# Graph-attention layers with multi-head attention and feed-forward, over sixteen graphs

A Trainium2 kernel in raw Bass, and a series of changes to it. Each change is traced through the code, then its result is given.

The kernel sends sixteen graphs of 512 nodes through a front half and a back half of attention and normalisation layers. Every engine walks the same merged list `order`, in which the front of graph `t + 1` is interleaved with the back of graph `t`; a prologue, a peeled `program(1, 0)`, a `Fori` loop and an epilogue (on sync also a peeled `program(B - 1, B - 2)` before the epilogue) cover all graphs. Each half owns a ring of three PSUM banks: the tensor engine waits on `drained` to claim a bank and increments `full`, and the scalar or vector engine empties the bank and increments `drained`. Attention logits live in `Z`, with two slots per half chosen by head parity. `Count.wait` turns a graph index and a count within the graph into a semaphore threshold, and inside a loop it skips a wait that an earlier wait in the same trip covers.

## The inputs

The reference program's inputs, by name, type and shape:

~~~text
x: float32 [16, 512, 256]
adj: int32 [512, 512]
L0_gnn_W: float32 [256, 128]
L0_gnn_a: float32 [2, 128, 1]
L1_gnn_Wq: float32 [256, 256]
L1_gnn_bq: float32 [256]
L1_gnn_Wk: float32 [256, 256]
L1_gnn_bk: float32 [256]
L1_gnn_Wv: float32 [256, 256]
L1_gnn_bv: float32 [256]
L1_gnn_Wo: float32 [256, 256]
L1_gnn_bo: float32 [256]
L2_gnn_W: float32 [256, 256]
L2_gnn_a_src: float32 [256]
L2_gnn_a_dst: float32 [256]
L3_gnn_W_heads: float32 [4, 256, 256]
L3_gnn_a_heads: float32 [4, 512]
L3_gnn_W_out: float32 [1024, 256]
L3_gnn_a_out: float32 [512]
L3_gnn_w1: float32 [256, 256]
L3_gnn_b1: float32 [256]
L3_gnn_w2: float32 [256, 256]
L3_gnn_b2: float32 [256]
L3_gnn_ln_gamma: float32 [256]
L3_gnn_ln_beta: float32 [256]
~~~

## The kernel

This version passes the check below. Parts that the changes do not touch are left out, as marked.

~~~python
from contextlib import ExitStack
import concourse.bass as bass
from concourse import mybir
F32 = mybir.dt.float32
F32R = mybir.dt.float32r
BF16 = mybir.dt.bfloat16
I32 = mybir.dt.int32
ALU = mybir.AluOpType
ACT = mybir.ActivationFunctionType
P = 128
B, N, D = 16, 512, 256
T = N // P
K = D // P
O0 = D // 2
H1 = 8
DH = D // H1
H3 = 4
BANK = 512
RING = 3
FAR = float(2 ** 60)
EPS = 1e-5
SCALE = float(DH) ** -0.5
SLOPE = {"L0": 0.2, "L2": 0.2, "L3": 0.01}
F_HEADS, B_HEADS = H1 + 2, H3 + 1
# ... lines 25 to 47 left out
def banks(half, stage, h):
    if stage in ("scores", "ptrans"):
        return T
    if stage in ("fcols", "fbc"):
        return 1
    if stage == "wh":
        return 1 if (half, h) == ("f", 0) else 2
    if stage == "attn":
        return (1 if h == 0 else 2 if h == 9 else 0) if half == "f" else 2
    if stage == "zbc":
        return 2 if half == "f" else 1
    return {"xpose": 2, "qk": 4, "v": 2, "oproj": 2, "w1": 2, "w2": 2}.get(stage, 0)
WEIGHT = {"xpose": 2, "fcols": 1, "bias": 1, "fbc": 4, "wh": 3, "exp": 3, "ptrans": 2, "attn": 3,
          "norm": 4, "qk": 6, "v": 3, "scores": 2.5, "zbc": 1.5, "oproj": 3, "w1": 3, "w2": 3, "affine": 2,
          "addh": 0, "xbo": 0, "xbeta": 0, "store": 0}
def merged(front, back):
    placed = []
    for half, stages in (("f", front), ("b", back)):
        total = sum(WEIGHT[s] for s, _ in stages)
        at = 0.0
        for n, (s, h) in enumerate(stages):
            placed.append((at / total, half, n, s, h))
            at += WEIGHT[s]
    return [(half, s, h) for _, half, _, s, h in sorted(placed)]
def first_jobs(half, stages):
    at, first = 0, {}
    for s, h in stages:
        if banks(half, s, h):
            first[s, h] = at
            at += banks(half, s, h)
    return first, at
class Count:
    def __init__(self, sem, per_graph):
        self.sem, self.per_graph = sem, per_graph
        self.met = {}
    def wait(self, eng, b, n, rider=None):
        if isinstance(b, int):
            if b * self.per_graph + n:
                eng.wait_ge(self.sem, b * self.per_graph + n)
            return
        if self.met.get((id(eng), id(b)), (-1, b))[0] >= n:
            return
        self.met[id(eng), id(b)] = n, b
        value = b * self.per_graph + n
        if rider is not None:
            eng.lower_val(value)
            eng.wait_ge(*rider)
        eng.wait_ge(self.sem, value)
class Ring:
    def __init__(self, ctx, nc, half, stages):
        self.first, self.jobs = first_jobs(half, stages)
        self.bank = [ctx.enter_context(nc.psum_tensor(f"{half}_ring{k}", [P, BANK], F32)) for k in range(RING)]
        uses = [(self.jobs - k + RING - 1) // RING for k in range(RING)]
        self.full = [Count(ctx.enter_context(nc.semaphore(f"{half}_full{k}")), uses[k]) for k in range(RING)]
        self.drained = [Count(ctx.enter_context(nc.semaphore(f"{half}_drained{k}")), uses[k]) for k in range(RING)]
    def job(self, stage, h, n=0):
        return self.first[stage, h] + n
    def ps(self, job):
        return self.bank[job % RING]
    def claim(self, pe, b, job):
        self.drained[job % RING].wait(pe, b, job // RING)
    def filled(self, ins, job):
        ins.then_inc(self.full[job % RING].sem, 1)
    def await_full(self, eng, b, job, rider=None):
        self.full[job % RING].wait(eng, b, job // RING + 1, rider)
    def taken(self, ins, job):
        ins.then_inc(self.drained[job % RING].sem, 1)
    def await_taken(self, eng, b, job, rider=None):
        self.drained[job % RING].wait(eng, b, job // RING + 1, rider)
def graph_layers(nc, x, adj, w, out):
    ctx = ExitStack()
    with ctx:
        def sb(name, shape, dt=F32):
            return ctx.enter_context(nc.sbuf_tensor(name, shape, dt))
        def sem(name):
            return ctx.enter_context(nc.semaphore(name))
# ... lines 124 to 126 left out
        heads_out = [ctx.enter_context(nc.psum_tensor(f"heads_out{k}", [P, BANK], F32)) for k in range(K)]
        W0 = sb("W0", [P, K, O0])
        WQ, WK, WV, WO = (sb(n, [P, K, D]) for n in ("WQ", "WK", "WV", "WO"))
# ... lines 130 to 133 left out
        WA = sb("WA", [P, 40])
# ... lines 135 to 155 left out
        Z = {h: sb(f"Z{h}", [P, 2, T, N]) for h in "fb"}
        FC = {h: sb(f"FC{h}", [P, T, 8]) for h in "fb"}
        G = {h: sb(f"G{h}", [P, 2, T]) for h in "fb"}
        NG = {h: sb(f"NG{h}", [P, 2, T]) for h in "fb"}
        NM = {h: sb(f"NM{h}", [P, 2, T]) for h in "fb"}
        ZS = {h: sb(f"ZS{h}", [P, 2, T]) for h in "fb"}
        RZ = {h: sb(f"RZ{h}", [P, 2, T]) for h in "fb"}
        zs1 = sb("zs1", [P, T, H1])
        rz1 = xtf[:, :, :].rearrange("p k (a d) -> p (k a) d", a=K)
        ST = {h: sb(f"ST{h}", [P, T, 6]) for h in "fb"}
        MV = {h: sb(f"MV{h}", [P, T, 2]) for h in "fb"}
        VE = {h: sb(f"VE{h}", [P, T]) for h in "fb"}
        RS = {h: sb(f"RS{h}", [P, T]) for h in "fb"}
# ... lines 169 to 191 left out
        def logit_steps(half, h):
            if half == "b":
                return 3 * h
            return 0 if h == 0 else 3 + (h - 1)
        def zbuf(half, h):
            return Z[half][:, h % 2]
        def pt(half, h):
            return ptf[:, h % 2] if half == "f" else ptb[:, :, :]
        def last_user(half, h):
            return (0, h - 2) if h >= 2 else (-1, F_HEADS - 2 + h)
        def await_zbuf(eng, half, b, h):
            back, before = last_user(half, h)
            if back and half == "b":
                normed["b"].wait(eng, b, 0)
                return
            if back and isinstance(b, int) and b == 0:
                return
            r = ring[half]
            r.await_full(eng, b + back, r.job("ptrans", before, T - 1))
        def additive(half, h):
            return half == "b" or h in (0, 9)
        def slope(half, h):
            return SLOPE["L3"] if half == "b" else SLOPE["L0"]
        def wa_of(half, h):
            if half == "f":
                return WA[:, 0:4].rearrange("p (k c) -> p k c", k=K) if h == 0 else \
                    WA[:, 4:8].rearrange("p (k c) -> p k c", k=K)
            return WA[:, 8:24].rearrange("p (k c) -> p k c", k=K) if h == 0 else \
                WA[:, 24:40].rearrange("p (k c) -> p k c", k=H3 * K)
        def fcol(half, h, which):
            c = 2 * h if half == "b" and h < H3 else 0
            return FC[half][:, :, c + which:c + which + 1]
        order = merged(front_stages(), back_stages())
        rider = (s_adj, 16)
        block = ctx.enter_context(nc.Block())
        def stages_of(b_front, b_back):
            for half, stage, h in order:
                b = b_front if half == "f" else b_back
                if b is not None:
                    yield half, stage, h, b
        @block.sync
        def _(sp):
            zf = Z["f"][:, :, :, :].rearrange("p a t n -> p (a t n)")
            zb = Z["b"][:, :, :, :].rearrange("p a t n -> p (a t n)")
            sp.dma_start(x_in[:, :, :], x[0]).then_inc(x_loaded.sem, 16)
            sp.dma_start(zb[:, 0:T * N].bitcast(I32), adj).then_inc(s_adj, 16)
            loads = [(A0, "a0"), (A2, "a2"), (A3, "a3"), (A4, "a4"), (zf[:, 0:256], "w0t"), (zf[:, 256:768], "w2t"),
                     (zf[:, T * N:2 * T * N], "w3t"), (zb[:, T * N:2 * T * N], "w4t"),
# ... lines 240 to 243 left out
            for dst, name in loads:
                dst = dst[(slice(None),) * len(dst.shape)]
                sp.dma_start(dst, w[name]).then_inc(s_w, 16)
            def one(a, b):
                return a[bass.ds(b, 1)].rearrange("o p t d -> (o p) t d")
            def program(b_front, b_back):
                for half, stage, h, b in stages_of(b_front, b_back):
                    if (half, stage) == ("f", "v"):
                        fr.await_taken(sp, b, fr.job("qk", 1, 3), rider)
                        for r in range(4):
                            rows = slice(DH * r, DH * (r + 1))
                            done = stacked[r].sem
                            for q in range(2):
                                sp.dma_start(stack[0:DH, :, q, r, :].bitcast(F32),
                                             parts[rows, :, 1 + q]).then_inc(done, 16)
                            for g, first in ((1, 1), (2, 0)):
                                src = parts[rows].rearrange("p m (a c) n -> p c (m a) n", c=2)
                                sp.dma_start(stack[DH * g:DH * (g + 1), :, :, r, :]
                                             .rearrange("p m q n -> p (m q) n").bitcast(F32),
                                             src[:, first]).then_inc(done, 16)
                    if (half, stage, h) == ("f", "norm", 0) and not (isinstance(b, int) and b == B - 1):
                        normed["f"].wait(sp, b, T, rider)
                        src = x[b + 1] if isinstance(b, int) else one(x, b + 1)
                        sp.dma_start(x_in[:, :, :], src).then_inc(x_loaded.sem, 16)
                    if (half, stage) == ("b", "store"):
                        normed["b"].wait(sp, b, 2 * T, rider)
                        dst = out[b] if isinstance(b, int) else one(out, b)
                        sp.dma_start(dst, ob[:, :, :]).then_inc(stored.sem, 16)
            program(0, None)
            program(1, 0)
            with sp.Fori(1, B - 2) as t:
                program(t + 1, t)
            program(B - 1, B - 2)
            program(None, B - 1)
            stored.wait(sp, B - 1, 16)
        @block.tensor
        def _(pe):
            pe.wait_ge(s_w, 16 * N_LOADS)
            pe.wait_ge(s_id, 3)
            zf = Z["f"][:, :, :, :].rearrange("p a t n -> p (a t n)")
            zb = Z["b"][:, :, :, :].rearrange("p a t n -> p (a t n)")
            w0t, w2t = zf[:, 0:256], zf[:, 256:768].rearrange("p (o f) -> p o f", o=K)
            w3t = zf[:, T * N:2 * T * N].rearrange("p (h o f) -> p h o f", h=H3, o=K)
            w4t = zb[:, T * N:2 * T * N].rearrange("p (o f) -> p o f", o=K)
            wa = heads_out[0]
            for k in range(K):
                fs = slice(k * P, (k + 1) * P)
                pe.matmul(wa[:, 2 * k:2 * k + 2], w0t[:, fs], A0[:, :], start=True, stop=True)
# ... lines 292 to 303 left out
            def turn(r, job, col, src):
                return pe.transpose(r.ps(job)[:, col:col + P], src, ident[:, :])
# ... lines 306 to 325 left out
            def input_ready(half, h, b):
                r = ring[half]
                if (half, h) == ("b", 4):
                    elu_done.wait(pe, b, H3)
                    return ht, H3 * K
                layer = {0: 0, 9: 2}.get(h, 1) if half == "f" else 0
                for k in range(K):
                    r.await_taken(pe, b, r.job("xpose", layer, k))
                return (xtf if half == "f" else xtb), K
# ... lines 335 to 346 left out
            def fbc(half, h, b):
                r = ring[half]
                r.await_taken(pe, b, r.job("fcols", 0 if half == "b" and h < H3 else h))
                job = r.job("fbc", h)
                r.claim(pe, b, job)
                for t in range(T):
                    last = turn(r, job, t * P, fcol(half, h, 1)[:, t, :].broadcast_to([P, P]))
                r.filled(last, job)
# ... lines 355 to 366 left out
                        else:
                            wt = W3[:, k, h, :] if h < H3 else W4[:, k, :]
                        last = pe.matmul(r.ps(job)[:, t % per * n:(t % per + 1) * n], src[:, k, t * P:(t + 1) * P], wt,
                                         start=k == 0, stop=k == tiles - 1)
                    if t % per == per - 1:
                        r.filled(last, job)
            def ptrans(half, h, b):
                r = ring[half]
                for t in range(T):
                    job = r.job("ptrans", h, t)
                    probs[half].wait(pe, b, T * h + t + 1)
                    r.claim(pe, b, job)
                    for j in range(T):
                        last = turn(r, job, j * P, zbuf(half, h)[:, t, j * P:(j + 1) * P])
                    r.filled(last, job)
            def turned_ready(half, h, b):
                r = ring[half]
                for t in range(T - RING, T):
                    r.await_taken(pe, b, r.job("ptrans", h, t))
            def attn(half, h, b):
                r = ring[half]
                turned_ready(half, h, b)
                if (half, h) == ("f", 0) or (half, h) == ("f", 9) or (half, h) == ("b", 4):
                    for n in range(banks(half, "wh", h)):
                        r.await_taken(pe, b, r.job("wh", h, n))
                    n = O0 if (half, h) == ("f", 0) else D
                    per = BANK // n
                    whs = whf if half == "f" else whb[:, 0]
                    for t in range(T):
                        job = r.job("attn", h, t // per)
                        if t % per == 0:
                            r.claim(pe, b, job)
                        for j in range(T):
                            last = pe.matmul(r.ps(job)[:, t % per * n:(t % per + 1) * n],
                                             pt(half, h)[:, j, t * P:(t + 1) * P], whs[:, j, 0:n],
                                             start=j == 0, stop=j == T - 1)
                        if t % per == per - 1:
                            r.filled(last, job)
                elif half == "f":
                    m, g = (h - 1) // 4, (h - 1) % 4
                    if h == 1:
                        for n in range(2):
                            r.await_taken(pe, b, r.job("v", 1, n))
                        o_ready.wait(pe, b, 0)
                    for j in range(T):
                        last = pe.matmul(heads_out[m][DH * g:DH * (g + 1), :], whf[:, j, DH * (h - 1):DH * h],
                                         pt(half, h)[:, j, :], start=j == 0, stop=j == T - 1)
                    last.then_inc(heads_done.sem, 1)
                else:
                    for n in range(2):
                        r.await_taken(pe, b, r.job("wh", h, n))
                    for k in range(K):
                        job = r.job("attn", h, k)
                        r.claim(pe, b, job)
                        for j in range(T):
                            last = pe.matmul(r.ps(job)[:, :], whb[:, h % 2, j, k * P:(k + 1) * P],
                                             pt(half, h)[:, j, :], start=j == 0, stop=j == T - 1)
                        r.filled(last, job)
# ... lines 425 to 441 left out
            def scores(h, b):
                m, g = (h - 1) // 4, (h - 1) % 4
                stacked[g].wait(pe, b, 64)
                for t in range(T):
                    job = fr.job("scores", h, t)
                    fr.claim(pe, b, job)
                    fr.filled(pe.matmul(fr.ps(job)[:, :], stack[0:3 * DH, m, 0, g, t * P:(t + 1) * P],
                                        stack[0:3 * DH, m, 1, g, :], start=True, stop=True), job)
            def project(r, stage, h, b, first, weights, src, ready):
                ready()
                for m in range(K):
                    job = r.job(stage, h, first + m)
                    r.claim(pe, b, job)
                    for k in range(K):
                        last = pe.matmul(r.ps(job)[:, :], weights[:, k, m * P:(m + 1) * P], src[:, k, :],
                                         start=k == 0, stop=k == K - 1)
                    r.filled(last, job)
            def project_nodes(r, stage, h, b, weights, src, ready):
                ready()
                for t in range(T):
                    job = r.job(stage, h, t // 2)
                    if t % 2 == 0:
                        r.claim(pe, b, job)
                    for k in range(K):
                        last = pe.matmul(r.ps(job)[:, t % 2 * D:(t % 2 + 1) * D], src[:, k, t * P:(t + 1) * P],
                                         weights[:, k, :], start=k == 0, stop=k == K - 1)
                    if t % 2 == 1:
                        r.filled(last, job)
            def program(b_front, b_back):
                for half, stage, h, b in stages_of(b_front, b_back):
                    if stage == "xpose":
                        xpose(half, h, b)
                    elif stage == "fcols":
                        fcols(half, h, b)
                    elif stage == "fbc":
                        fbc(half, h, b)
                    elif stage == "wh":
                        wh(half, h, b)
                    elif stage == "ptrans":
                        ptrans(half, h, b)
                    elif stage == "attn":
                        attn(half, h, b)
                    elif stage == "zbc":
                        zbc(half, h, b)
                    elif stage == "scores":
                        scores(h, b)
                    elif stage == "qk":
                        for i, weights in enumerate((WQ, WK)):
                            project(fr, "qk", 1, b, K * i, weights, xtf, lambda: input_ready("f", 1, b))
                    elif stage == "v":
                        project_nodes(fr, "v", 1, b, WV, xtf, lambda: None)
                    elif stage == "oproj":
                        project_nodes(fr, "oproj", 1, b, WO, xtf, lambda: o_ready.wait(pe, b, K))
                    elif stage == "w1":
                        project(bk, "w1", 4, b, 0, FF1, xtb,
                                lambda: [bk.await_taken(pe, b, bk.job("xpose", 4, k)) for k in range(K)])
                    elif stage == "w2":
                        project_nodes(bk, "w2", 4, b, FF2, ex[:, :].rearrange("p (k n) -> p k n", k=K),
                                      lambda: [bk.await_taken(pe, b, bk.job("w1", 4, k)) for k in range(K)])
            program(0, None)
            program(1, 0)
            with pe.Fori(1, B - 1) as t:
                program(t + 1, t)
            program(None, B - 1)
        def evac(eng, copy, me, half, stage, h, b):
            r = ring[half]
            def take(job, dst, src=None):
                r.await_full(eng, b, job)
                r.taken(copy(dst, r.ps(job)[:, :] if src is None else src), job)
            if stage == "xpose":
                xt = xtf if half == "f" else xtb
                for k in range(K):
                    if me == ("act", "dve")[k]:
                        take(r.job("xpose", h, k), xt[:, k, :])
            elif stage == "fcols" and me == "act":
                n = wa_of(half, h).shape[2]
                take(r.job("fcols", h), FC[half][:, :, 0:n],
                     r.ps(r.job("fcols", h))[:, 0:T * n].rearrange("p (t c) -> p t c", t=T))
            elif stage == "wh":
                whs = whf if half == "f" else whb[:, h % 2]
                if (half, h) == ("f", 0):
                    if me == "act":
                        job = r.job("wh", 0)
                        take(job, whs[:, :, 0:O0], r.ps(job)[:, :].rearrange("p (t n) -> p t n", t=T))
                else:
                    for n in range(2):
                        if me == ("act", "dve")[n]:
                            job = r.job("wh", h, n)
                            take(job, whs[:, 2 * n:2 * n + 2, :], r.ps(job)[:, :].rearrange("p (t n) -> p t n", t=2))
            elif stage == "ptrans":
                for t in range(T):
                    mine = "dve" if (half == "f" and 1 <= h <= H1 and t % 2) or (additive(half, h) and t == 3) else "act"
                    if me == mine:
                        if (half, h) == ("f", 1):
                            for g in range(4):
                                stacked[g].wait(eng, b, 64)
                        job = r.job("ptrans", h, t)
                        take(job, pt(half, h)[:, :, t * P:(t + 1) * P],
                             r.ps(job)[:, :].rearrange("p (j i) -> p j i", j=T))
        @block.scalar
        def _(act):
            act.wait_ge(s_wa, 1)
            act.activation(WA[:, :], heads_out[0][:, 0:40], ACT.Copy).then_inc(s_wa, 1)
            act.wait_ge(s_w, 16 * N_LOADS)
            def copy(dst, src):
                return act.activation(dst, src, ACT.Copy)
            def exp(half, h, b):
                logits[half].wait(act, b, logit_steps(half, h) + (3 if additive(half, h) else 1))
                z = zbuf(half, h)
                for t in range(T):
                    total = ZS[half][:, h % 2, t:t + 1] if additive(half, h) else zs1[:, t, h - 1:h]
                    act.activation(z[:, t, :], z[:, t, :], ACT.Exp, bias=NM[half][:, h % 2, t:t + 1],
                                   scale=1.0 if additive(half, h) else SCALE,
                                   accum_out=total).then_inc(probs[half].sem, 1)
            def program(b_front, b_back):
                for half, stage, h, b in stages_of(b_front, b_back):
                    r = ring[half]
                    evac(act, copy, "act", half, stage, h, b)
                    if stage == "exp":
                        exp(half, h, b)
                    elif stage == "qk":
                        for n in range(2 * K):
                            i, m = divmod(n, K)
                            job = r.job("qk", 1, n)
                            r.await_full(act, b, job)
                            act.activation(parts[:, m, 1 + i, :].bitcast(F32R), r.ps(job)[:, :], ACT.Identity,
                                           bias=BQK[:, i, m:m + 1]).then_inc(high_part.sem, 1)
                    elif (half, stage) == ("f", "zbc"):
                        for m in range(K):
                            job = r.job("zbc", 1, m)
                            r.await_full(act, b, job)
                            r.taken(copy(rzbf[:, m, :], r.ps(job)[:, :]), job)
                    elif (half, stage) == ("b", "zbc"):
                        job = r.job("zbc", h)
                        r.await_full(act, b, job)
                        r.taken(copy(rzbb[:, :], r.ps(job)[:, :]), job)
                    elif (half, stage) == ("b", "attn"):
                        for k in range(K):
                            r.await_taken(act, b, r.job("attn", h, k))
                        act.activation(ex[:, :], pre[:, :], ACT.Exp).then_inc(ex_done.sem, 1)
                    elif stage == "w1":
                        for m in range(K):
                            job = r.job("w1", 4, m)
                            r.await_full(act, b, job)
                            r.taken(act.activation(ex[:, m * N:(m + 1) * N], r.ps(job)[:, :], ACT.Relu,
                                                   bias=B1[:, m:m + 1]), job)
            program(0, None)
            program(1, 0)
            with act.Fori(1, B - 1) as t:
                program(t + 1, t)
            program(None, B - 1)
        @block.gpsimd
        def _(pool):
            pool.memset(ident[:, :], 0.0).then_inc(s_id, 1)
            pool.wait_ge(s_id, 1)
            pool.affine_select(out=ident[:, :], in_=ident[:, :], compare_op=ALU.not_equal, fill=1.0,
                               base=0, pattern=[[-1, P]], channel_multiplier=1).then_inc(s_id, 1)
            pool.memset(minus_half[:, :], -0.5).then_inc(s_id, 1)
            pool.wait_ge(s_id, 3)
            pool.wait_ge(s_wa, 1)
            pool.wait_ge(s_mask, 1)
            pool.wait_ge(s_w, 16 * N_LOADS)
            def row(v):
                return v[:, :].unsqueeze(1).broadcast_to([P, T, D])
            def program(b_front, b_back):
                for half, stage, h, b in stages_of(b_front, b_back):
                    r = ring[half]
                    if stage == "bias":
                        r.await_taken(pool, b, r.job("fcols", 0 if half == "b" and h < H3 else h))
                        await_zbuf(pool, half, b, h)
                        for t in range(T):
                            pool.tensor_tensor(zbuf(half, h)[:, t, :], mask[:, t, :],
                                               fcol(half, h, 0)[:, t, :].broadcast_to([P, N]),
                                               ALU.add).then_inc(biased[half].sem, 1)
                    elif stage == "addh":
                        r.await_taken(pool, b, r.job("wh", 0))
                        x_loaded.wait(pool, b, 16)
                        normed["f"].wait(pool, b, 0)
                        pool.tensor_tensor(yf[:, :, O0:D], x_in[:, :, O0:D], whf[:, :, 0:O0],
                                           ALU.add).then_inc(added["f"].sem, 1)
                    elif stage == "xbo":
                        normed["f"].wait(pool, b, T)
                        pool.tensor_tensor(yf[:, :, :], xf[:, :, :], row(BO), ALU.add).then_inc(added["f"].sem, 1)
                    elif stage == "xbeta":
                        normed["f"].wait(pool, b, 3 * T)
                        normed["b"].wait(pool, b, 0)
                        pool.tensor_tensor(xb[:, :, :], xf[:, :, :], row(BETA), ALU.add).then_inc(added["b"].sem, 1)
                    elif stage == "w2":
                        elu_done.wait(pool, b, B_HEADS)
                        pool.tensor_tensor(yb[:, :, :], ob[:, :, :], row(B2), ALU.add).then_inc(added["b"].sem, 1)
                    elif stage == "affine":
                        normed["b"].wait(pool, b, T)
                        pool.tensor_tensor(yb[:, :, :], ob[:, :, :], row(GAMMA), ALU.mult) \
                            .then_inc(added["b"].sem, 1)
                    elif stage == "norm":
                        n = h if half == "f" else h - 3
                        stats[half].wait(pool, b, 3 * n + 3)
                        pool.tensor_tensor(RS[half][:, :], VE[half][:, :], minus_half[:, :],
                                           ALU.pow).then_inc(rstd[half].sem, 1)
            program(0, None)
            program(1, 0)
            with pool.Fori(1, B - 1) as t:
                program(t + 1, t)
            program(None, B - 1)
        @block.vector
        def _(dve):
            dve.wait_ge(s_adj, 16)
            zb = Z["b"][:, :, :, :].rearrange("p a t n -> p (a t n)")
            dve.tensor_scalar(mask[:, :, :].rearrange("p t n -> p (t n)"), zb[:, 0:T * N].bitcast(I32), FAR, -FAR,
                              ALU.mult, ALU.add).then_inc(s_mask, 1)
            dve.wait_ge(s_mask, 1)
            dve.wait_ge(s_w, 16 * N_LOADS)
            dve.wait_ge(s_wa, 2)
            def copy(dst, src):
                return dve.tensor_copy(dst, src)
            def maxima(half, h, b):
                r = ring[half]
                z, g, ng, nm = zbuf(half, h), G[half][:, h % 2], NG[half][:, h % 2], NM[half][:, h % 2]
                step = logit_steps(half, h)
                if additive(half, h):
                    job = r.job("fbc", h)
                    r.await_full(dve, b, job, rider)
                    for t in range(T):
                        index = (0 if h == 0 else 1) if half == "f" else h
                        biased[half].wait(dve, b, T * index + t + 1, rider)
                        last = dve.tensor_tensor_reduce(z[:, t, :], r.ps(job)[:, :], z[:, t, :], 1.0, -3e38,
                                                        ALU.add, ALU.max, g[:, t:t + 1])
                    r.taken(last, job)
                    r.await_taken(dve, b, job)
                    dve.tensor_scalar(ng, g, -1.0, None, ALU.mult).then_inc(logits[half].sem, 1)
                    flat = z.rearrange("p t n -> p (t n)")
                    dve.scalar_tensor_tensor(out=flat, in0=flat, scalar=slope(half, h), in1=flat,
                                             op0=ALU.mult, op1=ALU.max).then_inc(logits[half].sem, 1)
                    logits[half].wait(dve, b, step + 1)
                    dve.scalar_tensor_tensor(out=nm, in0=ng, scalar=slope(half, h), in1=ng,
                                             op0=ALU.mult, op1=ALU.min).then_inc(logits[half].sem, 1)
                else:
                    for t in range(T):
                        job = r.job("scores", h, t)
                        r.await_full(dve, b, job, rider)
                        r.taken(dve.tensor_tensor_reduce(z[:, t, :], r.ps(job)[:, :], mask[:, t, :], 1.0, -3e38,
                                                         ALU.add, ALU.max, g[:, t:t + 1]), job)
                    r.await_taken(dve, b, job)
                    dve.tensor_scalar(nm, g, -SCALE, None, ALU.mult).then_inc(logits[half].sem, 1)
            def recip(half, h, b):
                probs[half].wait(dve, b, T * h + T)
                if (half, h) == ("f", H1):
                    dve.reciprocal(rz1[:, :, :].rearrange("p t (h d) -> p (t h) d", h=H1),
                                   zs1[:, :, :].rearrange("p t h -> p (t h)").unsqueeze(2)
                                   .broadcast_to([P, T * H1, DH])).then_inc(recips["f"].sem, 1)
                else:
                    dve.reciprocal(RZ[half][:, h % 2, :], ZS[half][:, h % 2, :]).then_inc(recips[half].sem, 1)
            def elu(h, b, dst):
                ex_done.wait(dve, b, h + 1)
                dve.tensor_scalar(ex[:, :], ex[:, :], 1.0, -1.0, ALU.min, ALU.add).then_inc(elu_low.sem, 1)
                elu_low.wait(dve, b, h + 1)
                dve.tensor_tensor(dst, pre[:, :], ex[:, :], ALU.max).then_inc(elu_done.sem, 1)
            def attn(half, h, b):
                r = ring[half]
                if half == "f" and not additive(half, h):
                    return
                rz = RZ[half][:, h % 2]
                if half == "f":
                    recips["f"].wait(dve, b, 1 if h == 0 else 3)
                    n = O0 if h == 0 else D
                    per = BANK // n
                    src = x_in if h == 0 else xf
                    for t in range(T):
                        job = r.job("attn", h, t // per)
                        if t % per == 0:
                            r.await_full(dve, b, job)
                        last = dve.scalar_tensor_tensor(out=yf[:, t, 0:n], in0=r.ps(job)[:, t % per * n:(t % per + 1) * n],
                                                        scalar=rz[:, t:t + 1], in1=src[:, t, 0:n],
                                                        op0=ALU.mult, op1=ALU.add)
                        if t % per == per - 1:
                            r.taken(last, job)
                elif h < H3:
                    r.await_taken(dve, b, r.job("zbc", h))
                    for k in range(K):
                        job = r.job("attn", h, k)
                        r.await_full(dve, b, job)
                        r.taken(dve.tensor_tensor(pre[:, k * N:(k + 1) * N], r.ps(job)[:, :], rzbb[:, :], ALU.mult), job)
                    elu(h, b, ht[:, K * h:K * (h + 1), :].rearrange("p k n -> p (k n)"))
                else:
                    recips["b"].wait(dve, b, B_HEADS)
                    for t in range(T):
                        job = r.job("attn", h, t // 2)
                        if t % 2 == 0:
                            r.await_full(dve, b, job)
                        last = dve.tensor_scalar(pre[:, t * D:(t + 1) * D], r.ps(job)[:, t % 2 * D:(t % 2 + 1) * D],
                                                 rz[:, t:t + 1], None, ALU.mult)
                        if t % 2 == 1:
                            r.taken(last, job)
                    stored.wait(dve, b, 0)
                    elu(h, b, ob[:, :, :].rearrange("p t d -> p (t d)"))
            def norm(half, n, y, dst, b, ready):
# ... lines 738 to 740 left out
                last.then_inc(stats[half].sem, 1)
                stats[half].wait(dve, b, 3 * n + 1, rider)
                for t in range(T):
                    last = dve.bn_aggr(MV[half][:, t, :], ST[half][:, t, :])
                last.then_inc(stats[half].sem, 1)
                stats[half].wait(dve, b, 3 * n + 2)
                dve.tensor_scalar(VE[half][:, :], MV[half][:, :, 1], EPS, None, ALU.add).then_inc(stats[half].sem, 1)
                rstd[half].wait(dve, b, n + 1)
                for t in range(T):
                    dve.tensor_scalar(dst[:, t, :], y[:, t, :], MV[half][:, t, 0:1], RS[half][:, t:t + 1],
                                      ALU.subtract, ALU.mult).then_inc(normed[half].sem, 1)
            def program(b_front, b_back):
                for half, stage, h, b in stages_of(b_front, b_back):
# ... lines 754 to 764 left out
                            job = r.job("qk", 1, n)
                            high_part.wait(dve, b, n + 1)
                            r.taken(dve.scalar_tensor_tensor(
                                out=parts[:, m, 3 * i, :].bitcast(F32R), in0=r.ps(job)[:, :],
                                scalar=BQK[:, i, m:m + 1], in1=parts[:, m, 1 + i, :],
                                op0=ALU.add, op1=ALU.subtract), job)
                    elif stage == "v":
                        for n in range(2):
                            job = r.job("v", 1, n)
                            r.await_full(dve, b, job)
                            r.taken(dve.tensor_tensor(whf[:, 2 * n:2 * n + 2, :],
                                                      r.ps(job)[:, :].rearrange("p (t n) -> p t n", t=2),
                                                      BV[:, :].unsqueeze(1).broadcast_to([P, 2, D]), ALU.add), job)
                    elif (half, stage) == ("f", "zbc"):
                        heads_done.wait(dve, b, H1)
                        for m in range(K):
                            r.await_taken(dve, b, r.job("zbc", 1, m))
                        for m in range(K):
                            dve.tensor_tensor(xtf[:, m, :], heads_out[m][:, :], rzbf[:, m, :],
                                              ALU.mult).then_inc(o_ready.sem, 1)
                    elif stage == "oproj" or stage == "w2":
                        y = yf if stage == "oproj" else yb
                        added[half].wait(dve, b, 2)
                        for n in range(2):
                            job = r.job(stage, h, n)
                            r.await_full(dve, b, job)
                            r.taken(dve.tensor_tensor(y[:, 2 * n:2 * n + 2, :],
                                                      r.ps(job)[:, :].rearrange("p (t n) -> p t n", t=2),
                                                      y[:, 2 * n:2 * n + 2, :], ALU.add), job)
                    elif (half, stage) == ("f", "norm"):
                        def ready():
                            for job in {0: [r.job("attn", 0)], 1: [r.job("oproj", 1, k) for k in range(2)],
                                        2: [r.job("attn", 9, k) for k in range(2)]}[h]:
                                r.await_taken(dve, b, job)
                            if h == 0:
                                added["f"].wait(dve, b, 1)
                                if not isinstance(b, int):
                                    added["b"].wait(dve, b - 1, 1)
                                    bk.await_full(dve, b - 1, bk.job("xpose", 0, K - 1))
                        norm("f", h, yf, xf, b, ready)
                    elif (half, stage, h) == ("b", "norm", 3):
                        norm("b", 0, yb, ob, b,
                             lambda: [r.await_taken(dve, b, r.job("w2", 4, k)) for k in range(2)])
                    elif (half, stage, h) == ("b", "norm", 4):
                        norm("b", 1, yb, ob, b, lambda: summed.wait(dve, b, 1))
                    elif stage == "affine":
                        added["b"].wait(dve, b, 3)
                        dve.tensor_tensor(yb[:, :, :], yb[:, :, :], xb[:, :, :], ALU.add).then_inc(summed.sem, 1)
            program(0, None)
            program(1, 0)
            with dve.Fori(1, B - 1) as t:
                program(t + 1, t)
            program(None, B - 1)
N_LOADS = 25
def kernel(**inputs):
    import numpy as np
    import concourse.bacc as bacc
    from concourse.bass_utils import run_bass_kernel_spmd as run
    a = {k: np.asarray(v) for k, v in inputs.items()}
    def tiles(m):
        return m.reshape(m.shape[0] // P, P, *m.shape[1:]).swapaxes(0, 1)
    def rows(v):
        return np.broadcast_to(v, (P, v.shape[0]))
    h0, w3, a3 = a["L0_gnn_a"], a["L3_gnn_W_heads"], a["L3_gnn_a_heads"]
    data = {
        "x": a["x"].reshape(B, T, P, D).swapaxes(1, 2), "adj": tiles(a["adj"]).reshape(P, T * N),
        "w0": tiles(a["L0_gnn_W"]), "w0t": a["L0_gnn_W"].T, "a0": h0[:, :, 0].T,
        "wq": tiles(a["L1_gnn_Wq"].T), "wk": tiles(a["L1_gnn_Wk"].T), "wv": tiles(a["L1_gnn_Wv"].T),
# ... lines 833 to 847 left out
    dram = {k: nc.dram_tensor(k + "_dram", v.shape, mybir.dt.from_np(v.dtype), kind="ExternalInput").ap()
            for k, v in data.items()}
    out = nc.dram_tensor("out_dram", (B, P, T, D), F32, kind="ExternalOutput").ap()
# ... lines 851 to 855 left out
~~~

## The check

Each version is built for the chip and then run in the instruction-level simulator with its race detector on. The run must end, and the outputs must be finite and agree with the reference within bounds. A version can fail by a data race (a PSUM bank conflict among them), a semaphore race, a deadlock, NaN or inf, wrong values, a read of memory that it has not written, or a refusal by the build. The simulator fills memory that was never written with NaN and refuses most reads of bytes that still belong to an earlier tile.

## Change 1, to the kernel above

~~~diff
--- before.py
+++ after.py
@@ -79,15 +79,11 @@
 class Count:
     def __init__(self, sem, per_graph):
         self.sem, self.per_graph = sem, per_graph
-        self.met = {}
     def wait(self, eng, b, n, rider=None):
         if isinstance(b, int):
             if b * self.per_graph + n:
                 eng.wait_ge(self.sem, b * self.per_graph + n)
             return
-        if self.met.get((id(eng), id(b)), (-1, b))[0] >= n:
-            return
-        self.met[id(eng), id(b)] = n, b
         value = b * self.per_graph + n
         if rider is not None:
             eng.lower_val(value)
@@ -270,8 +266,7 @@
                         dst = out[b] if isinstance(b, int) else one(out, b)
                         sp.dma_start(dst, ob[:, :, :]).then_inc(stored.sem, 16)
             program(0, None)
-            program(1, 0)
-            with sp.Fori(1, B - 2) as t:
+            with sp.Fori(0, B - 2) as t:
                 program(t + 1, t)
             program(B - 1, B - 2)
             program(None, B - 1)
@@ -381,7 +376,7 @@
                     r.filled(last, job)
             def turned_ready(half, h, b):
                 r = ring[half]
-                for t in range(T - RING, T):
+                for t in range(T):
                     r.await_taken(pe, b, r.job("ptrans", h, t))
             def attn(half, h, b):
                 r = ring[half]
@@ -499,8 +494,7 @@
                         project_nodes(bk, "w2", 4, b, FF2, ex[:, :].rearrange("p (k n) -> p k n", k=K),
                                       lambda: [bk.await_taken(pe, b, bk.job("w1", 4, k)) for k in range(K)])
             program(0, None)
-            program(1, 0)
-            with pe.Fori(1, B - 1) as t:
+            with pe.Fori(0, B - 1) as t:
                 program(t + 1, t)
             program(None, B - 1)
         def evac(eng, copy, me, half, stage, h, b):
@@ -586,8 +580,7 @@
                             r.taken(act.activation(ex[:, m * N:(m + 1) * N], r.ps(job)[:, :], ACT.Relu,
                                                    bias=B1[:, m:m + 1]), job)
             program(0, None)
-            program(1, 0)
-            with act.Fori(1, B - 1) as t:
+            with act.Fori(0, B - 1) as t:
                 program(t + 1, t)
             program(None, B - 1)
         @block.gpsimd
@@ -639,8 +632,7 @@
                         pool.tensor_tensor(RS[half][:, :], VE[half][:, :], minus_half[:, :],
                                            ALU.pow).then_inc(rstd[half].sem, 1)
             program(0, None)
-            program(1, 0)
-            with pool.Fori(1, B - 1) as t:
+            with pool.Fori(0, B - 1) as t:
                 program(t + 1, t)
             program(None, B - 1)
         @block.vector
@@ -779,7 +771,6 @@
                         heads_done.wait(dve, b, H1)
                         for m in range(K):
                             r.await_taken(dve, b, r.job("zbc", 1, m))
-                        for m in range(K):
                             dve.tensor_tensor(xtf[:, m, :], heads_out[m][:, :], rzbf[:, m, :],
                                               ALU.mult).then_inc(o_ready.sem, 1)
                     elif stage == "oproj" or stage == "w2":
@@ -811,8 +802,7 @@
                         added["b"].wait(dve, b, 3)
                         dve.tensor_tensor(yb[:, :, :], yb[:, :, :], xb[:, :, :], ALU.add).then_inc(summed.sem, 1)
             program(0, None)
-            program(1, 0)
-            with dve.Fori(1, B - 1) as t:
+            with dve.Fori(0, B - 1) as t:
                 program(t + 1, t)
             program(None, B - 1)
 N_LOADS = 25
~~~

The change drops `Count.met`, starts every engine's `Fori` at 0 instead of peeling `program(1, 0)`, makes `turned_ready` wait on all `T` jobs, and merges the two front `zbc` loops on the vector engine. Two things are to be checked: whether each write of `xtf[:, m, :]` follows every tensor-engine read of `rz1`, and whether the symbolic waits in `Count.wait` are right at `t = 0`.

`rz1` is `xtf` viewed as `"p k (a d) -> p (k a) d"`, so `rz1[:, 0, :]` is `xtf[:, 0, 0:256]`. `recip` stores heads 5 to 8 in its columns 128 to 255. The scalar engine copies a full 512-column bank per `zbc` job into `rzbf[:, m, :]`, which scales `heads_out[m]`, heads 4m+1 to 4m+4 over all nodes. Job 1 therefore has to turn `rz1[:, 0, 128:256]`, which lies in `xtf[:, 0, :]`.

Jobs 0 and 1 are neighbours in a ring of three and have different `drained` semaphores. In the merged loop, trip `m = 0` waits for job 0 alone and then writes all 512 columns of `xtf[:, 0, :]`. Job 1's `await_taken` comes after that write, and `heads_done` counts `attn` matmuls. The write races the tensor engine's reads for job 1.

In `Count.wait`, `t = 0` gives the front `b = 1` and the back `b = 0`, the thresholds the integers gave, and without `met` only more waits are issued. That place holds; the kernel breaks on `xtf`.

Verdict: it fails with a data race.

Result: the version failed with a data race.

~~~text
RaceCondition: Single-core race (core 0)
WRITE(xtf) without proper synchronization with prior op READ(xtf) which is PE instruction #319, but this WRITE is only synchronized with PE instructions through #318.
Prior Instruction I-674 :  PE Matmult wait:S[f_drained2]>=27 out=[dt.float32@f_ring2_set:[[512, 128], [1, 128]]] in=[dt.float32@ident_set:[[128, 128], [1, 128]], dt.float32@xtf_set+128:[[1024, 128], [1, 128]]] start_tensor_calc=True stop_tensor_calc=True is_transpose=True tile_size=(128, 128) tile_position=(0, 0) 
Current Instruction I-3591 : DVE TensorTensor wait:S[f_drained1]>=28 out=[dt.float32@xtf_set:[[1024, 128], [1, 512]]] in=[dt.float32@heads_out0_set:[[512, 128], [1, 512]], dt.float32@rzbf_set:[[1024, 128], [1, 512]]] op=AluOpType.mult  update:S[o_ready]++1
~~~

## Change 2, to the kernel above

~~~diff
--- before.py
+++ after.py
@@ -270,8 +270,7 @@
                         dst = out[b] if isinstance(b, int) else one(out, b)
                         sp.dma_start(dst, ob[:, :, :]).then_inc(stored.sem, 16)
             program(0, None)
-            program(1, 0)
-            with sp.Fori(1, B - 2) as t:
+            with sp.Fori(0, B - 2) as t:
                 program(t + 1, t)
             program(B - 1, B - 2)
             program(None, B - 1)
@@ -639,8 +638,7 @@
                         pool.tensor_tensor(RS[half][:, :], VE[half][:, :], minus_half[:, :],
                                            ALU.pow).then_inc(rstd[half].sem, 1)
             program(0, None)
-            program(1, 0)
-            with pool.Fori(1, B - 1) as t:
+            with pool.Fori(0, B - 1) as t:
                 program(t + 1, t)
             program(None, B - 1)
         @block.vector
~~~

The change removes the peeled `program(1, 0)` from the sync and gpsimd streams and starts their `Fori` loops at 0, leaving the other engines peeled. Two things are to be checked: whether `await_zbuf` on gpsimd guards the same `Z` buffers at `t = 0` with a symbolic `b`, and whether the sync loop still loads each `x[b + 1]` and stores each `out[b]` exactly once.

On gpsimd, `bias` calls `await_zbuf` with front `b = t + 1` and back `b = t`. At `t = 0`, back heads 0 and 1 reach `normed["b"].wait(eng, b, 0)` with threshold 0, where the integer path issued nothing; graph 0 has no predecessor. Back heads 2 to 4 wait for job 3 of `ptrans` of head `h - 2` in graph 0. Front head 0 waits for head 8 of graph 0, since `b + back` is 0, and head 9 for head 7 of graph 1. The integers gave the same thresholds. Job 3's increment rides on the head's last transpose, and the Trainium skill's page "TensorE: Matmul & The Clock Gate" has matmuls complete in program order, so every read of the slot is over.

On sync, `x[0]` is loaded first and `program(0, None)` loads `x[1]`. `Fori(0, B - 2)` runs `t` from 0 to 13, loading `x[2]` to `x[15]` and storing `out[0]` to `out[13]`. `program(B - 1, B - 2)` loads nothing and stores `out[14]`; the epilogue stores `out[15]`. That is sixteen loads and sixteen stores, each once.

Verdict: it passes the check.

Result: the version passed the check.

## Change 3, to the kernel above

~~~diff
--- before.py
+++ after.py
@@ -676,9 +676,12 @@
                     dve.scalar_tensor_tensor(out=nm, in0=ng, scalar=slope(half, h), in1=ng,
                                              op0=ALU.mult, op1=ALU.min).then_inc(logits[half].sem, 1)
                 else:
+                    await_zbuf(dve, half, b, h)
                     for t in range(T):
                         job = r.job("scores", h, t)
-                        r.await_full(dve, b, job, rider)
+                        r.await_full(dve, b, job, rider if t else None)
+                        if t == 0:
+                            dve.wait_ge(*rider)
                         r.taken(dve.tensor_tensor_reduce(z[:, t, :], r.ps(job)[:, :], mask[:, t, :], 1.0, -3e38,
                                                          ALU.add, ALU.max, g[:, t:t + 1]), job)
                     r.await_taken(dve, b, job)
~~~

The change calls `await_zbuf` before the vector engine's `scores` loop in `maxima`, and at `t == 0` moves the `rider` wait after `await_full`. Two things are to be checked: whether the `ptrans` job that `await_zbuf` names can fill without needing the vector work queued behind that wait, and whether the `s_adj` wait is already satisfied wherever `dve.wait_ge(*rider)` is now issued.

The branch serves front heads 1 to 8. For `h >= 2`, `last_user` names head `h - 2`, and `await_zbuf` waits for job 3 of its `ptrans`. That job needs `probs` from `exp`, which needs the `logits` of the earlier `maxima(h - 2)`. Its bank was job 0's, which the scalar engine takes. In this branch the unchanged kernel rewrites the same `Z` slot behind no wait but the one on `scores`, and it passes the check, so either the tensor stream turns head `h - 2` before `scores(h)`, or the vector engine has already waited for that job 3, which it takes itself in `evac`. In the first case, matmuls complete in program order (the Trainium skill, "TensorE: Matmul & The Clock Gate"), so the `scores` job 0 wait already standing here was met only after that job 3 had filled. No vector work behind the new wait is needed. For head 1 the wait names job 3 of head 9 of graph `b - 1`, which the vector engine itself took in the previous `program` call, and `await_zbuf` returns at integer `b = 0`.

`rider` is `(s_adj, 16)`. The `adj` load adds 16, and the vector block opens with `dve.wait_ge(s_adj, 16)`, so the moved wait is already met. At `t == 0` both waits still precede the `tensor_tensor_reduce`.

Verdict: it passes the check.

Result: the version passed the check.

## Change 4, on top of change 2

~~~diff
--- before.py
+++ after.py
@@ -85,9 +85,6 @@
             if b * self.per_graph + n:
                 eng.wait_ge(self.sem, b * self.per_graph + n)
             return
-        if self.met.get((id(eng), id(b)), (-1, b))[0] >= n:
-            return
-        self.met[id(eng), id(b)] = n, b
         value = b * self.per_graph + n
         if rider is not None:
             eng.lower_val(value)
@@ -380,7 +377,7 @@
                     r.filled(last, job)
             def turned_ready(half, h, b):
                 r = ring[half]
-                for t in range(T - RING, T):
+                for t in range(T):
                     r.await_taken(pe, b, r.job("ptrans", h, t))
             def attn(half, h, b):
                 r = ring[half]
@@ -498,8 +495,7 @@
                         project_nodes(bk, "w2", 4, b, FF2, ex[:, :].rearrange("p (k n) -> p k n", k=K),
                                       lambda: [bk.await_taken(pe, b, bk.job("w1", 4, k)) for k in range(K)])
             program(0, None)
-            program(1, 0)
-            with pe.Fori(1, B - 1) as t:
+            with pe.Fori(0, B - 1) as t:
                 program(t + 1, t)
             program(None, B - 1)
         def evac(eng, copy, me, half, stage, h, b):
@@ -585,8 +581,7 @@
                             r.taken(act.activation(ex[:, m * N:(m + 1) * N], r.ps(job)[:, :], ACT.Relu,
                                                    bias=B1[:, m:m + 1]), job)
             program(0, None)
-            program(1, 0)
-            with act.Fori(1, B - 1) as t:
+            with act.Fori(0, B - 1) as t:
                 program(t + 1, t)
             program(None, B - 1)
         @block.gpsimd
@@ -674,9 +669,12 @@
                     dve.scalar_tensor_tensor(out=nm, in0=ng, scalar=slope(half, h), in1=ng,
                                              op0=ALU.mult, op1=ALU.min).then_inc(logits[half].sem, 1)
                 else:
+                    await_zbuf(dve, half, b, h)
                     for t in range(T):
                         job = r.job("scores", h, t)
-                        r.await_full(dve, b, job, rider)
+                        r.await_full(dve, b, job, rider if t else None)
+                        if t == 0:
+                            dve.wait_ge(*rider)
                         r.taken(dve.tensor_tensor_reduce(z[:, t, :], r.ps(job)[:, :], mask[:, t, :], 1.0, -3e38,
                                                          ALU.add, ALU.max, g[:, t:t + 1]), job)
                     r.await_taken(dve, b, job)
~~~

The change removes the wait-skipping in `Count.wait`, widens `turned_ready` to all `T` jobs, starts the tensor and scalar loops at 0, and adds `await_zbuf` with a moved `rider` to `maxima`. Two things are to be checked: whether the `ptrans` job awaited by `await_zbuf` can fill before the vector engine proceeds, and whether unrolled and looped streams agree on every semaphore count for graphs 0 and 1.

For heads 2 to 8 the new wait names job 3 of `ptrans` for head `h - 2`. Its `probs` come from `exp`, fed by `maxima(h - 2)`, which is earlier in the vector stream. The version it starts from rewrites that slot in this branch behind no wait but the one on `scores`, so either its tensor stream turns head `h - 2` before `scores(h)`, and the vector engine already stopped there until later tensor work filled, or the vector engine has already waited for that job 3, which it takes itself in `evac`. Head 1 names head 9 of the preceding graph, whose job 3 the vector engine took in the previous `program` call. In `turned_ready` the added job 0 has threshold `job // RING + 1`, which job 3's claim of the same bank has already waited for. The moved `rider` was met by the vector block's first line.

The vector engine runs `program(1, 0)` and then `t` from 1 to 14; tensor, scalar and gpsimd run `t` from 0 to 14. Both make 15 calls. At `t = 0`, `b * self.per_graph + n` uses 1 and 0, exactly the integers, and a zero threshold passes at once. Increments ride on the same instructions, and dropping the `met` test only restores waits already covered. The counts agree.

Verdict: it passes the check.

Result: the version passed the check.

## Change 5, on top of change 4

~~~diff
--- before.py
+++ after.py
@@ -79,7 +79,6 @@
 class Count:
     def __init__(self, sem, per_graph):
         self.sem, self.per_graph = sem, per_graph
-        self.met = {}
     def wait(self, eng, b, n, rider=None):
         if isinstance(b, int):
             if b * self.per_graph + n:
@@ -672,9 +671,7 @@
                     await_zbuf(dve, half, b, h)
                     for t in range(T):
                         job = r.job("scores", h, t)
-                        r.await_full(dve, b, job, rider if t else None)
-                        if t == 0:
-                            dve.wait_ge(*rider)
+                        r.await_full(dve, b, job, rider)
                         r.taken(dve.tensor_tensor_reduce(z[:, t, :], r.ps(job)[:, :], mask[:, t, :], 1.0, -3e38,
                                                          ALU.add, ALU.max, g[:, t:t + 1]), job)
                     r.await_taken(dve, b, job)
@@ -807,8 +804,7 @@
                         added["b"].wait(dve, b, 3)
                         dve.tensor_tensor(yb[:, :, :], yb[:, :, :], xb[:, :, :], ALU.add).then_inc(summed.sem, 1)
             program(0, None)
-            program(1, 0)
-            with dve.Fori(1, B - 1) as t:
+            with dve.Fori(0, B - 1) as t:
                 program(t + 1, t)
             program(None, B - 1)
 N_LOADS = 25
~~~

The change deletes the `self.met` initialiser, passes `rider` to every `scores` `await_full` in `maxima`, and starts the vector engine's `Fori` at 0. Two things are to be checked: whether the waits on `added["b"]` and the back `xpose` before front `norm` 0 can be met at `t = 0`, and whether `await_full` still orders each `scores` read with `rider` issued before its semaphore wait.

At `t = 0` front `norm` 0 handles graph 1, and `added["b"].wait(dve, b - 1, 1)` has threshold 1. `xbeta` for graph 0 supplies it after `normed["f"]` reaches `3 * T`, which is 12, and `normed["b"]` reaches 0. The twelve come from the three front norms of `program(0, None)`, four increments each, ahead of this wait in the vector stream. The `xpose` wait has threshold `job // RING + 1` for graph 0's back half. `order` is one list for every call, and the version it starts from already meets both waits from `t = 1` at these positions. At `t = 0` the conditions on an earlier back graph fall to zero, so both are met.

With `rider`, `Count.wait` issues `eng.lower_val(value)`, then `eng.wait_ge(*rider)`, then `eng.wait_ge(self.sem, value)`. `s_adj` reached 16 at the block's first line, so the middle wait passes. The `full` wait still precedes `tensor_tensor_reduce`, and `fr.filled` attaches its increment to the matmul that writes the bank. Each read stays ordered. `self.met` has no reader left in `Count`.

Verdict: it passes the check.

Result: the version passed the check.

## Change 6, on top of change 2

~~~diff
--- before.py
+++ after.py
@@ -585,8 +585,7 @@
                             r.taken(act.activation(ex[:, m * N:(m + 1) * N], r.ps(job)[:, :], ACT.Relu,
                                                    bias=B1[:, m:m + 1]), job)
             program(0, None)
-            program(1, 0)
-            with act.Fori(1, B - 1) as t:
+            with act.Fori(0, B - 1) as t:
                 program(t + 1, t)
             program(None, B - 1)
         @block.gpsimd
@@ -809,8 +808,7 @@
                         added["b"].wait(dve, b, 3)
                         dve.tensor_tensor(yb[:, :, :], yb[:, :, :], xb[:, :, :], ALU.add).then_inc(summed.sem, 1)
             program(0, None)
-            program(1, 0)
-            with dve.Fori(1, B - 1) as t:
+            with dve.Fori(0, B - 1) as t:
                 program(t + 1, t)
             program(None, B - 1)
 N_LOADS = 25
~~~

The change removes the peeled `program(1, 0)` from the scalar and vector streams and starts their loops at 0, so only the tensor engine keeps it. Two things are to be checked: whether the front `norm` waits on `added["b"]` and the back `xpose` at `b - 1` can be met at `t = 0`, and whether waits skipped through `met` are covered by earlier waits in the same iteration.

At `t = 0` the vector engine's front `norm` 0 works on graph 1, so `b - 1` is 0. `added["b"]` must reach 1, which `xbeta` of graph 0 gives once `normed["f"]` is at 12; `program(0, None)` supplies those twelve from three norms of `T = 4` writes. `bk.await_full` needs its bank filled `job // RING + 1` times, the last time by graph 0's `xpose`, which the tensor engine issues in its peeled `program(1, 0)`. Both streams follow `order`, the list by which the same two waits are met from `t = 1` in the version it starts from. With no back graph before 0, fewer conditions stand in front of them, so both are met.

`met` is keyed by engine and by the object `b`, and it keeps `b` alive, so `t + 1`, `t` and a fresh `b - 1` never share an entry. It skips only when an earlier wait on that semaphore had at least the same `n`. For head 1 the scalar engine waits for `stacked[g]` at 64 at `ptrans` tile 0 and skips the same 64 at tile 2. The first wait is issued again every trip, and these counts only rise. Every skip is covered.

Verdict: it passes the check.

Result: the version passed the check.
